# A change to a kernel

A Trainium2 kernel in Tile for eight cores. Each change is traced through the code before it is run; then its result is given, and at the end why.

## The inputs

From the reference program:

~~~python
kernel_name = 'mk_seq_postln_d1_jaxref_r4_cd425a'
~~~

The reference program's inputs, by name, type and shape, before any split over the cores:

~~~text
L0_attn_x: bfloat16 [8, 512, 256]
L0_attn_ln_w: bfloat16 [2, 256]
L0_attn_ln_b: bfloat16 [2, 256]
L0_attn_in_proj_w: bfloat16 [2, 1160, 256]
L0_attn_conv_w: bfloat16 [2, 640, 4]
L0_attn_conv_b: bfloat16 [2, 640]
L0_attn_dt_bias: bfloat16 [2, 8]
L0_attn_A_log: bfloat16 [2, 8]
L0_attn_D: bfloat16 [2, 8]
L0_attn_rms_w: bfloat16 [2, 512]
L0_attn_out_proj_w: bfloat16 [2, 256, 512]
L0_ffn_gate_w: bfloat16 [256, 8]
L0_ffn_gate_b: bfloat16 [8]
L0_ffn_w1: bfloat16 [8, 256, 2048]
L0_ffn_b1: bfloat16 [8, 2048]
L0_ffn_w2: bfloat16 [8, 1024, 256]
L0_ffn_b2: bfloat16 [8, 256]
~~~

## The kernel

This version passes the check below.

~~~python
import concourse.bass as bass
from concourse import mybir
from concourse import replica_groups as rg
F32 = mybir.dt.float32
F16 = mybir.dt.float16
BF16 = mybir.dt.bfloat16
ALU = mybir.AluOpType
ACT = mybir.ActivationFunctionType
EPS = 1e-5
CAP = 192
PRIO = 400
def input_shard_spec():
    return {"L0_attn_x": (("core_a", "core_b", "hbm"), None, None)}
def kernel(tc, ins, outs):
    nc = tc.nc
    V, S, G, T = nc.vector, nc.scalar, nc.gpsimd, nc.tensor
    out = outs[0]
    P = 128
    x_d = ins["L0_attn_x"]
    from contextlib import ExitStack
    with ExitStack() as es:
        cst = es.enter_context(tc.sbuf_pool(name="cst", bufs=1))
        sm = es.enter_context(tc.sbuf_pool(name="sm", bufs=2))
        aes = ExitStack()
        aw = aes.enter_context(tc.sbuf_pool(name="aw", bufs=1))
        wp = aes.enter_context(tc.sbuf_pool(name="wp", bufs=1))
        wk2 = aes.enter_context(tc.sbuf_pool(name="wk2", bufs=2))
        wk4 = aes.enter_context(tc.sbuf_pool(name="wk4", bufs=4))
        wk3 = aes.enter_context(tc.sbuf_pool(name="wk3", bufs=3))
        psM = aes.enter_context(tc.psum_pool(name="psM", bufs=2))
        psE = aes.enter_context(tc.psum_pool(name="psE", bufs=2))
        psS = aes.enter_context(tc.psum_pool(name="psS", bufs=1))
        xb = cst.tile([P, 4, 256], BF16, name="xb")
        nc.sync.dma_start(xb[:], x_d[0].rearrange("(c p) d -> p c d", p=P))
        wn, wdt, won = [], [], []
        rows = aw.tile([26, P], BF16, name="rows")
        cwr = aw.tile([10, 512], BF16, name="cwr")
        dtbr = aw.tile([1, 16], BF16, name="dtbr")
        AD = aw.tile([P, 2, 16], BF16, name="AD")
        def load_w(l):
            w_d = ins["L0_attn_in_proj_w"]
            wn.append(wp.tile([P, 9, 256], BF16, name=f"wn{l}"))
            wdt.append(wp.tile([8, 256], BF16, name=f"wdt{l}"))
            won.append(wp.tile([P, 2, 512], BF16, name=f"won{l}"))
            nc.sync.dma_start(wn[l][:, 4:9, :], w_d[l, 512:1152, :].rearrange("(j p) d -> p j d", p=P))
            nc.sync.dma_start(wdt[l][:], w_d[l, 1152:1160, :])
            nc.sync.dma_start(wn[l][:, 0:4, :], w_d[l, 0:512, :].rearrange("(j p) d -> p j d", p=P))
            nc.sync.dma_start(won[l][:], ins["L0_attn_out_proj_w"][l].rearrange("(j p) d -> p j d", p=P))
        nc.scalar.dma_start(rows[10:14, :], ins["L0_attn_ln_w"][:, :].rearrange("l (j p) -> (l j) p", p=P))
        nc.scalar.dma_start(rows[14:18, :], ins["L0_attn_ln_b"][:, :].rearrange("l (j p) -> (l j) p", p=P))
        nc.scalar.dma_start(rows[0:10, :], ins["L0_attn_conv_b"][:, :].rearrange("l (j p) -> (l j) p", p=P))
        nc.scalar.dma_start(rows[18:26, :], ins["L0_attn_rms_w"][:, :].rearrange("l (j p) -> (l j) p", p=P))
        nc.gpsimd.dma_start(cwr[:], ins["L0_attn_conv_w"][:, :, :].rearrange("l (j p) k -> (l j) (p k)", p=P))
        load_w(0)
        nc.gpsimd.dma_start(dtbr[:], ins["L0_attn_dt_bias"][:, :].rearrange("(o l) h -> o (l h)", o=1))
        nc.gpsimd.dma_start(AD[:, 0, :], ins["L0_attn_A_log"][:, :].flatten().partition_broadcast(P))
        nc.gpsimd.dma_start(AD[:, 1, :], ins["L0_attn_D"][:, :].flatten().partition_broadcast(P))
        load_w(1)
        gwb = cst.tile([P, 2, 8], BF16, name="gwb")
        nc.sync.dma_start(gwb[:], ins["L0_ffn_gate_w"][:, :].rearrange("(k p) e -> p k e", p=P))
        gbb = cst.tile([1, 8], BF16, name="gbb")
        nc.sync.dma_start(gbb[:], ins["L0_ffn_gate_b"][:].rearrange("(o e) -> o e", o=1))
        b1b = cst.tile([P, P], BF16, name="b1b")
        nc.sync.dma_start(b1b[:], ins["L0_ffn_b1"][:, :].rearrange("e (j p) -> (e j) p", p=P))
        b2b = cst.tile([8, 256], BF16, name="b2b")
        nc.sync.dma_start(b2b[:], ins["L0_ffn_b2"][:, :])
        w1s, w2s = [], []
        def load_expert(e, pool):
            w = pool.tile([P, 2, 2048], BF16, name=f"w1_{e}")
            nc.sync.dma_start(w[:], ins["L0_ffn_w1"][e].rearrange("(k p) f -> p k f", p=P))
            w1s.append(w)
            w = pool.tile([P, 8, 256], BF16, name=f"w2_{e}")
            nc.sync.dma_start(w[:], ins["L0_ffn_w2"][e].rearrange("(k p) f -> p k f", p=P))
            w2s.append(w)
        for e in range(6):
            load_expert(e, cst)
        nc.scalar.preload_act_table_set("natural_log_exp_and_others")
        wz = cst.tile([P, 256], F16, name="wz")
        V.memset(wz[:], 1.0)
        ones = cst.tile([P, P], F16, name="ones")
        V.memset(ones[:], 1.0)
        nhalf = cst.tile([P, 4], F32, name="nhalf")
        V.memset(nhalf[:], -0.5)
        epsT = cst.tile([P, 1], F32, name="epsT")
        V.memset(epsT[:], EPS)
        def sel(nm, op, pat, base, cm, dt=F16):
            t = cst.tile([P, P], dt, name=nm)
            G.affine_select(out=t[:], in_=ones[:], pattern=pat, compare_op=op, fill=0.0, base=base, channel_multiplier=cm)
            return t
        identb = sel("identb", ALU.is_equal, [[-1, P]], 0, 1, BF16)
        ident = sel("ident", ALU.is_equal, [[-1, P]], 0, 1)
        tri_inc = sel("tri_inc", ALU.is_ge, [[1, P]], 0, -1)
        tri_gt = sel("tri_gt", ALU.is_gt, [[-1, P]], 0, 1)
        tri_lt = sel("tri_lt", ALU.is_gt, [[1, P]], 0, -1)
        iotai = cst.tile([P, CAP], mybir.dt.int32, name="iotai")
        G.iota(iotai[:], pattern=[[1, CAP]], base=1, channel_multiplier=0)
        iota = cst.tile([P, CAP], F16, name="iota")
        G.tensor_copy(iota[:], iotai[:])
        gw = cst.tile([P, 2, 8], F16, name="gw")
        G.tensor_copy(gw[:], gwb[:])
        b1 = cst.tile([P, 8, 16], F32, name="b1")
        b2 = cst.tile([8, 256], F16, name="b2")
        G.tensor_copy(b2[:], b2b[:])
        vec = aw.tile([P, 26], F32, name="vec")
        cwf = aw.tile([P, 4, 10], F32, name="cwf")
        Aneg = aw.tile([P, 16], F32, name="Aneg")
        Dp = aw.tile([P, 2, 4], F32, name="Dp")
        BTs = []
        for i in range(2):
            t = aw.tile([P, 256], F16, name=f"BT{i}")
            V.memset(t[64:128, :], 0.0)
            BTs.append(t)
        pres = []
        for l in range(2):
            t = aw.tile([P, 5, 516], F16, name=f"pre{l}")
            V.memset(t[:, :, 0:4], 0.0)
            pres.append(t)
        WT = [aw.tile([P, 2, 1160], F16, name=f"WT{l}") for l in range(2)]
        WoT = [aw.tile([P, 4, 256], F16, name=f"WoT{l}") for l in range(2)]
        dconv = [aw.tile([P, 5, 4, P], F16, name=f"dconv{l}") for l in range(2)]
        dD = [aw.tile([P, 4, P], F16, name=f"dD{l}") for l in range(2)]
        def warm(ps, n, rhs=None):
            for _ in range(n):
                T.matmul(ps[:, 256:512], wz[:, 0:128], wz[:] if rhs is None else rhs, start=False, stop=True, skip_group_check=True)
        def prep_vec():
            ps = psM.tile([P, 26], BF16, name="mm", tag="mm")
            T.transpose(ps[:], rows[:], identb[0:26, 0:26])
            V.tensor_copy(vec[:], ps[:])
        def prep_cw():
            ps = psM.tile([P, 4, 10], BF16, name="mm", tag="mm")
            for k in range(4):
                T.transpose(ps[:, k, :], cwr[:].rearrange("r (p k) -> r k p", k=4)[:, k, :], identb[0:10, 0:10])
            V.tensor_copy(cwf[:], ps[:])
        def prep_b1():
            ps = psM.tile([P, P], BF16, name="mm", tag="mm")
            T.transpose(ps[:], b1b[:], identb[:])
            V.tensor_copy(b1[:].rearrange("p e j -> p (e j)"), ps[:])
        def prep_AD():
            S.activation(Aneg[:], AD[:, 0, :], ACT.Exp)
            G.tensor_scalar(Aneg[:], Aneg[:], -1.0, None, ALU.mult)
            for l in range(2):
                for hh in range(2):
                    G.tensor_copy(Dp[64 * hh:64 * hh + 64, l, :], AD[64 * hh:64 * hh + 64, 1, :].rearrange("p (l q two) -> p l q two", l=2, two=2)[:, l, :, hh])
        def prep_xbc(l):
            for k in range(2):
                ps = psM.tile([P, 5, P], BF16, name="mm", tag="mm")
                for j in range(5):
                    T.transpose(ps[:, j, :], wn[l][:, 4 + j, k * P:(k + 1) * P], identb[:])
                S.copy(WT[l][:, k, 512:1152], ps[:].rearrange("p a b -> p (a b)"))
            ps = psM.tile([P, 2, 8], BF16, name="mm", tag="mm")
            for k in range(2):
                T.transpose(ps[:, k, :], wdt[l][:, k * P:(k + 1) * P], identb[0:8, 0:8])
            S.copy(WT[l][:, :, 1152:1160], ps[:])
        def prep_z(l):
            for k in range(2):
                ps = psM.tile([P, 4, P], BF16, name="mm", tag="mm")
                for j in range(4):
                    T.transpose(ps[:, j, :], wn[l][:, j, k * P:(k + 1) * P], identb[:])
                S.copy(WT[l][:, k, 0:512], ps[:].rearrange("p a b -> p (a b)"))
        def prep_o(l):
            ps = psM.tile([P, 4, 256], BF16, name="mm", tag="mm")
            for j in range(4):
                for m in range(2):
                    T.transpose(ps[:, j, m * P:(m + 1) * P], won[l][:, m, j * P:(j + 1) * P], identb[:])
            for j in range(4):
                V.tensor_scalar(WoT[l][:, j, :], ps[:, j, :], vec[:, 18 + 4 * l + j:19 + 4 * l + j], None, ALU.mult)
        def prep_dconv(l, eng):
            for j in (4, 0, 1, 2, 3):
                for k in range(4):
                    eng.tensor_scalar(dconv[l][:, j, k, :], ident[:], cwf[:, k, 5 * l + j:5 * l + j + 1], None, ALU.mult)
        def prep_dD(l, eng):
            for j in range(4):
                eng.tensor_scalar(dD[l][:, j, :], ident[:], Dp[:, l, j:j + 1], None, ALU.mult)
        x1T = cst.tile([P, 2, 512], F16, name="x1T")
        hn = [cst.tile([P, 4, 256], F32, name=f"hn{l}") for l in range(2)]
        hx = cst.tile([P, 4, 256], F32, name="hx")
        hs = [xb, hn[0]]
        res = [xb, hx]
        x1h = cst.tile([P, 4, 256], F16, name="x1h")
        Ps0 = cst.tile([P, 4, 2 * CAP], F16, name="Ps0")
        xg0 = cst.tile([P, 2, 2 * CAP], F16, name="xg0")
        gmv = cst.tile([P, 4, 2], F32, name="gmv")
        grs = cst.tile([P, 4], F32, name="grs")
        lg = cst.tile([P, 4, 8], F32, name="lg")
        m8 = cst.tile([P, 4, 8], F32, name="m8")
        mk = cst.tile([P, 4, 8], F16, name="mk")
        posm = cst.tile([P, 4, 8], F32, name="posm")
        st = {}
        def ln2(src, c0, dst, tag, pool):
            bs = sm.tile([P, 2, 6], F32, name="bs" + tag)
            mv = sm.tile([P, 2, 2], F32, name="mv" + tag)
            rs = sm.tile([P, 2], F32, name="rs" + tag)
            for c in range(2):
                V.bn_stats(bs[:, c, :], src[:, c0 + c, :])
                V.bn_aggr(mv[:, c, :], bs[:, c, :])
            if pool:
                V.tensor_scalar(rs[:], mv[:, :, 1], EPS, None, ALU.add)
                G.tensor_tensor(rs[:], rs[:], nhalf[:, 0:2], ALU.pow)
            else:
                S.activation(rs[:], mv[:, :, 1], ACT.Ln, bias=epsT[:])
                S.activation(rs[:], rs[:], ACT.Exp, scale=-0.5)
            for c in range(2):
                V.tensor_scalar(dst(c), src[:, c0 + c, :], mv[:, c, 0:1], rs[:, c:c + 1], ALU.subtract, ALU.mult)
        def A_steps(l, g):
            D = st[(l, g)] = {}
            c0 = 2 * g
            def a0():
                u = D["u"] = wk2.tile([P, 2, 256], F16, name="u")
                ln2(hs[l], c0, lambda c: u[:, c, :], "a", (l, g) == (1, 1))
            def a1():
                uT = D["uT"] = wk2.tile([P, 2, 256], F16, name="uT")
                pst = psM.tile([P, 4, 2, P], F16, name="mm", tag="mm")
                ps = pst[:, 0:2]
                if (l, g) != (0, 0):
                    for k in range(6):
                        T.transpose(pst[:, 3, 1, :], ident[:], ident[:])
                if (l, g) == (1, 1):
                    for k in range(12):
                        T.transpose(pst[:, 3, 1, :], st[(1, 0)]["E"][:, 1, 0, :], ident[:])
                for k in range(2):
                    for c in range(2):
                        T.transpose(ps[:, k, c, :], D["u"][:, c, k * P:(k + 1) * P], ident[:])
                for k in range(2):
                    w, b = vec[:, 10 + 2 * l + k:11 + 2 * l + k], vec[:, 14 + 2 * l + k:15 + 2 * l + k]
                    if (k == 0 and (l, g) != (1, 0)) or (l, g) == (1, 1):
                        V.tensor_scalar(uT[:, k, :], ps[:, k].rearrange("p c t -> p (c t)"), w, b, ALU.mult, ALU.add)
                    else:
                        S.activation(uT[:, k, :], ps[:, k].rearrange("p c t -> p (c t)"), ACT.Identity, bias=b, scale=w)
            def a2():
                pst = psS.tile([P, 512], F32, name="sm", tag="sm")
                ps = pst[:, 0:16].rearrange("p (c h) -> p c h", c=2)
                for c in range(2):
                    T.matmul(ps[:, c, :], ones[0:1, :], dtbr[:, 8 * l:8 * l + 8], start=(c == 0), stop=False, skip_group_check=True)
                    for k in range(2):
                        T.matmul(ps[:, c, :], D["uT"][:, k, c * P:(c + 1) * P], WT[l][:, k, 1152:1160], start=False, stop=(k == 1), skip_group_check=True)
                D["pdt"] = ps
            def a2s():
                ps = D["pdt"]
                ab = sm.tile([P, 2, 8], F32, name="ab")
                S.activation(ab[:], ps, ACT.Abs)
                S.activation(ab[:], ab[:], ACT.Exp, scale=-1.0)
                S.activation(ab[:], ab[:], ACT.Ln, bias=1.0)
                dt = D["dt"] = wk2.tile([P, 2, 8], F32, name="dt")
                V.scalar_tensor_tensor(dt[:], ps, 0.0, ab[:], ALU.max, ALU.add)
                dA = sm.tile([P, 2, 8], F32, name="dA")
                V.tensor_tensor(dA[:], dt[:], Aneg[:, 8 * l:8 * l + 8].unsqueeze(1).broadcast_to([P, 2, 8]), ALU.mult)
                dAh = D["dAh"] = wk2.tile([P, 2, 8], F16, name="dAh")
                V.tensor_scalar(dAh[:], dA[:], -30000.0, None, ALU.max)
                Wt = D["Wt"] = [wk3.tile([P, 8, P], F16, name="Wt") for _ in range(2)]
                for c in range(2):
                    for eng, o in ((V, slice(0, 4)), (G, slice(4, 8))):
                        eng.tensor_tensor(Wt[c][:, o], tri_inc[:].unsqueeze(1).broadcast_to([P, 4, P]),
                                          dAh[:, c, o].unsqueeze(2).broadcast_to([P, 4, P]), ALU.mult)
            def a3(js):
                def f():
                    ps = psM.tile([P, 2, 256], F32, name="mm", tag="mm")
                    n = len(js)
                    for i, j in enumerate(js):
                        for k in range(2):
                            T.matmul(ps[:, i, :], WT[l][:, k, 512 + j * P:512 + (j + 1) * P], D["uT"][:, k, :], start=(i == 0 and k == 0), stop=(k == 1), skip_group_check=True)
                    (S.copy if (js[0] == 0 and (l, g) != (1, 1)) or (l, g) == (1, 0) else V.tensor_copy)(pres[l][:, js[0]:js[0] + n, 4 + 256 * g:260 + 256 * g], ps[:, 0:n, :])
                return f
            def a4():
                ps = psS.tile([P, 2, 8], F32, name="sm", tag="sm")
                T.matmul(ps[:].rearrange("p c h -> p (c h)"), tri_gt[:], D["dAh"][:].rearrange("p c h -> p (c h)"), start=True, stop=True)
                de = D["de"] = wk2.tile([P, 2, 8], F16, name="de")
                S.activation(de[:], ps[:], ACT.Exp)
                D["L"] = [wk4.tile([P, 8, P], F16, name="L") for _ in range(2)]
                D["E"] = wk2.tile([P, 2, 4, P], F16, name="E")
                D["El"] = wk2.tile([P, 2, 4, 1], F32, name="El")
            def a5(c, q):
                def f():
                    ps = psE.tile([P, 4, P], F32, name="pe", tag="pe")
                    T.matmul(ps[:], tri_gt[:], D["Wt"][c][:, 4 * q:4 * q + 4, :], start=True, stop=True)
                    S.activation(D["L"][c][:, 4 * q:4 * q + 4, :], ps[:], ACT.Exp)
                return f
            def a5e(c):
                def f():
                    ps = psE.tile([P, 4, P], F32, name="pe", tag="pe")
                    for hh in range(2):
                        T.matmul(ps[64 * hh:64 * hh + 64], ones[:, 0:64], D["Wt"][c][:].rearrange("p (q two) t -> p q two t", two=2)[:, :, hh, :], start=True, stop=True, skip_group_check=True)
                    S.activation(D["E"][:, c], ps[:], ACT.Exp)
                    S.activation(D["El"][:, c], ps[:, :, P - 1:P], ACT.Exp)
                return f
            def a6(js):
                def f():
                    if js[0] == 4:
                        D["xT"] = wk2.tile([P, 4, 256], F16, name="xT")
                        D["CC"] = wk2.tile([P, 256], F16, name="CC")
                        D["BT"] = BTs[g]
                    ps = psM.tile([P, 2, 256], F32, name="mm", tag="mm")
                    for i, j in enumerate(js):
                        for k in range(4):
                            T.matmul(ps[:, i, :], dconv[l][:, j, k, :], pres[l][:, j, 256 * g + 1 + k:256 * g + 257 + k], start=(i == 0 and k == 0), stop=(k == 3), skip_group_check=True)
                    for i, j in enumerate(js):
                        cb = vec[:, 5 * l + j:5 * l + j + 1]
                        if j < 4:
                            S.activation(D["xT"][:, j, :], ps[:, i, :], ACT.Silu, bias=cb)
                        else:
                            S.activation(D["BT"][0:64, :], ps[0:64, i, :], ACT.Silu, bias=cb[0:64])
                            S.activation(D["CC"][64:128, :], ps[64:128, i, :], ACT.Silu, bias=cb[64:128])
                            V.tensor_copy(D["CC"][0:64, :], D["CC"][64:128, :])
                return f
            def a7(jp):
                def f():
                    if jp == 0:
                        D["zs"] = wk2.tile([P, 4, 256], F16, name="zs")
                    ps = psM.tile([P, 2, 256], F32, name="mm", tag="mm")
                    for i in range(2):
                        j = 2 * jp + i
                        for k in range(2):
                            T.matmul(ps[:, i, :], WT[l][:, k, j * P:(j + 1) * P], D["uT"][:, k, :], start=(i == 0 and k == 0), stop=(k == 1), skip_group_check=True)
                    S.activation(D["zs"][:, 2 * jp:2 * jp + 2, :], ps[:], ACT.Silu)
                return f
            def hp(f):
                def g():
                    with tc.high_priority(offset=PRIO):
                        f()
                return g
            H = dict(ln=hp(a0), uT=hp(a1), dt=hp(a2), sp=hp(a2s), p4=a3((4,)), p01=a3((0, 1)), p23=a3((2, 3)), de=a4)
            C = dict(L=[a5(0, 0), a5(0, 1), a5(1, 0), a5(1, 1)], E=[a5e(0), a5e(1)], bc=a6((4,)), x=[a6((0, 1)), a6((2, 3))], z=[a7(0), a7(1)])
            return H, C
        def B_pre(l, g):
            D = st[(l, g)]
            def p0():
                px = psS.tile([P, 2, 4, P], F16, name="px", tag="px")
                for cc in range(2):
                    for j in range(4):
                        T.transpose(px[:, cc, j, :], D["xT"][:, j, cc * P:cc * P + P], ident[:])
                pb = psS.tile([P, 2, P], F16, name="pbt", tag="sm")
                for cc in range(2):
                    T.transpose(pb[:, cc, :], D["BT"][:, cc * P:cc * P + P], ident[:])
                xdt = D["xdt"] = wk2.tile([P, 2, 8, 64], F16, name="xdt")
                Bt = D["Bt"] = wk2.tile([P, 2, 64], F16, name="Bt")
                S.copy(Bt[:], pb[:, :, 0:64])
                D["xdd"] = []
                for cc in range(2):
                    V.tensor_tensor(xdt[:, cc], px[:, cc].rearrange("p a (b q) -> p (a b) q", q=64),
                                    D["dt"][:, cc, :].unsqueeze(2).broadcast_to([P, 8, 64]), ALU.mult)
                    if 2 * g + cc < 3:
                        xdd = wk2.tile([P, 8, 64], F16, name="xdd")
                        G.tensor_tensor(xdd[:], xdt[:, cc], D["de"][:, cc, :].unsqueeze(2).broadcast_to([P, 8, 64]), ALU.mult)
                        D["xdd"].append(xdd)
            def p1():
                pg = psS.tile([P, 2, P], F32, name="pg", tag="pb")
                for cc in range(2):
                    T.matmul(pg[:, cc, :], D["BT"][:, cc * P:cc * P + P], D["CC"][:, cc * P:cc * P + P], start=(cc == 0), stop=True, skip_group_check=True)
                Gm = wk2.tile([P, 2, P], F16, name="Gm")
                V.tensor_tensor(Gm[:], pg[:], tri_inc[:].unsqueeze(1).broadcast_to([P, 2, P]), ALU.mult)
                D["M"] = []
                for cc in range(2):
                    M = wk2.tile([P, 8, P], F16, name="M")
                    V.tensor_tensor(M[:], D["L"][cc][:], Gm[:, cc, :].unsqueeze(1).broadcast_to([P, 8, P]), ALU.mult)
                    D["M"].append(M)
                    if 2 * g + cc > 0:
                        (G if (l, g) == (1, 1) else V).tensor_tensor(D["E"][:, cc], D["E"][:, cc], D["CC"][:, cc * P:cc * P + P].unsqueeze(1).broadcast_to([P, 4, P]), ALU.mult)
            return [p0, p1]
        def B_steps(l, g, cc):
            D = st[(l, g)]
            c = 2 * g + cc
            cs = slice(cc * P, cc * P + P)
            R = {}
            def b2():
                py = R["py"] = (psE.tile([P, 4, P], F32, name="pe", tag="pe") if (g, cc) == (1, 1) else psS.tile([P, 4, P], F32, name="py", tag="py"))
                for q in range(4):
                    T.matmul(py[:, q, :], dD[l][:, q, :], D["xT"][:, q, cs], start=(q == 0), stop=False, skip_group_check=True)
                if c > 0:
                    S0 = st[(l, "S")]
                    for h in range(8):
                        o = slice((h % 2) * 64, (h % 2) * 64 + 64)
                        T.matmul(py[o, h // 2, :], S0[o, h // 2, :], D["E"][o, cc, h // 2, :], start=False, stop=False, skip_group_check=True)
            def b3():
                py = R["py"]
                for h in range(8):
                    o = (h % 2) * 64
                    T.matmul(py[o:o + 64, h // 2, :], D["xdt"][:, cc, h, :], D["M"][cc][:, h, :], start=False, stop=True, skip_group_check=True)
                if cc == 0:
                    D["yz"] = wk2.tile([P, 4, 256], F16, name="yz")
                if c < 3:
                    pS = psS.tile([P, 4, 64], F32, name="pb", tag="pb")
                    for hh in range(2):
                        T.matmul(pS[64 * hh:64 * hh + 64], D["Bt"][:, cc, :], D["xdd"][cc][:].rearrange("p (q two) x -> p q two x", two=2)[:, :, hh, :], start=True, stop=True, skip_group_check=True)
                    Sn = wk2.tile([P, 4, 64], F16, name="Sn")
                    if c == 0:
                        V.tensor_copy(Sn[:], pS[:])
                    else:
                        tmp = wk2.tile([P, 4, 64], F32, name="tmp")
                        (G if l == 1 else V).tensor_tensor(tmp[:], st[(l, "S")][:], D["El"][:, cc].broadcast_to([P, 4, 64]), ALU.mult)
                        V.tensor_tensor(Sn[:], pS[:], tmp[:], ALU.add)
                    st[(l, "S")] = Sn
                V.tensor_tensor(D["yz"][:, :, cs], py[:], D["zs"][:, :, cs], ALU.mult)
                sq = R["sq"] = wk2.tile([P, 4, P], BF16, name="sq")
                if (l, g) == (1, 1):
                    S.activation(sq[:], D["yz"][:, :, cs], ACT.Square)
                else:
                    V.tensor_tensor(sq[:], D["yz"][:, :, cs], D["yz"][:, :, cs], ALU.mult)
            def b4():
                pqt = psS.tile([P, 512], F32, name="sm", tag="sm")
                pq = pqt[:, 0:1]
                if l == 1 or c == 3:
                    warm(pqt, 4)
                for j in range(4):
                    T.matmul(pq, R["sq"][:, j, :], ones[:, 0:1], start=(j == 0), stop=(j == 3), skip_group_check=True)
                rr = sm.tile([P, 1], F32, name="rr")
                V.tensor_scalar(rr[:], pq, 1.0 / 512.0, EPS, ALU.mult, ALU.add)
                G.tensor_tensor(rr[:], rr[:], nhalf[:, 0:1], ALU.pow)
                po = psS.tile([P, 256], F32, name="pb", tag="pb")
                for j in range(4):
                    T.matmul(po[:], D["yz"][:, j, cs], WoT[l][:, j, :], start=(j == 0), stop=(j == 3))
                V.scalar_tensor_tensor(hn[l][:, c, :], po[:], rr[:], res[l][:, c, :], ALU.mult, ALU.add)
                if l == 0:
                    G.tensor_tensor(hx[:, c, :], hn[0][:, c, :], xb[:, c, :], ALU.add)
            return [b2, b3, b4]
        def G_steps(c):
            ya = hn[1][:, c, :]
            def g0():
                bs = sm.tile([P, 6], F32, name="gbs")
                V.bn_stats(bs[:], ya)
                V.bn_aggr(gmv[:, c, :], bs[:])
                S.activation(grs[:, c:c + 1], gmv[:, c, 1:2], ACT.Ln, bias=epsT[:])
                S.activation(grs[:, c:c + 1], grs[:, c:c + 1], ACT.Exp, scale=-0.5)
                V.tensor_scalar(x1h[:, c, :], ya, gmv[:, c, 0:1], grs[:, c:c + 1], ALU.subtract, ALU.mult)
            def g1():
                ps = psE.tile([P, 8, P], F16, name="pe", tag="pe")
                for k in range(6):
                    T.transpose(ps[:, 7, :], ident[:], ident[:])
                for k in range(2):
                    T.transpose(ps[:, k, :], x1h[:, c, k * P:(k + 1) * P], ident[:])
                (S.copy if c > 1 else V.tensor_copy)(x1T[:, :, c * P:(c + 1) * P], ps[:, 0:2, :])
                pgt = psM.tile([P, 512], F32, name="mm", tag="mm")
                pg = pgt[:, 0:8]
                T.matmul(pg, ones[0:1, :], gbb[:], start=True, stop=False, skip_group_check=True)
                warm(pgt, 3)
                for k in range(2):
                    T.matmul(pg, x1T[:, k, c * P:(c + 1) * P], gw[:, k, :], start=False, stop=(k == 1), skip_group_check=True)
                st[("pg", c)] = pg
            def g2():
                pg = st[("pg", c)]
                V.max(m8[:, c, :], pg)
                V.tensor_scalar(mk[:, c, :], pg, m8[:, c, 1:2], None, ALU.is_ge)
                ppt = psS.tile([P, 512], F32, name="px", tag="px")
                pp = ppt[:, 0:8]
                warm(ppt, 3)
                for i in range(c):
                    T.matmul(pp, ones[:], mk[:, i, :], start=(i == 0), stop=False, skip_group_check=True)
                T.matmul(pp, tri_lt[:], mk[:, c, :], start=(c == 0), stop=True, skip_group_check=True)
                V.scalar_tensor_tensor(posm[:, c, :], pp, 1.0, mk[:, c, :], ALU.add, ALU.mult)
                for i in range(2):
                    V.tensor_scalar(Ps0[:, c, i * CAP:(i + 1) * CAP], iota[:], posm[:, c, i:i + 1], None, ALU.is_equal)
                if c == 0:
                    st["gat"] = [psS.tile([P, 512], F32, name="py", tag="py"), psS.tile([P, 512], F32, name="pb", tag="pb")]
                for k in range(2):
                    T.matmul(st["gat"][k][:, 0:2 * CAP], x1h[:, c, k * P:(k + 1) * P], Ps0[:, c, :], start=(c == 0), stop=(c == 3), skip_group_check=True)
                if c == 3:
                    fin = psE.tile([P, 512], F32, name="pe", tag="pe")
                    for n, rhs in ((8, mk[:, 3, :].unsqueeze(1).broadcast_to([P, 16, 8])), (5, Ps0[:, 3, 0:P])):
                        for _ in range(n):
                            T.matmul(fin[:, 0:P], wz[:, 0:P], rhs, start=True, stop=True, skip_group_check=True)
                if c == 3:
                    silu_set()
                    V.tensor_copy(xg0[:, 0, :], st["gat"][0][:, 0:2 * CAP])
                    S.copy(xg0[:, 1, :], st["gat"][1][:, 0:2 * CAP])
                V.tensor_copy(lg[:, c, :], pg)
            return [g0, g1, g2]
        def merge(a, b):
            i = 0
            for n, f in enumerate(a):
                f()
                while i < len(b) and (i + 1) * len(a) <= (n + 1) * len(b):
                    b[i]()
                    i += 1
            for f in b[i:]:
                f()
        def exp_set():
            nc.scalar.preload_act_table_set("natural_log_exp_and_others")
        def silu_set():
            nc.scalar.preload_act_table_set("silu_and_others")
        def run(*fs):
            for f in fs:
                f()
        order = tc.manual_schedule(engines={mybir.EngineType.Activation})
        with order:
            (H0, C0), (H1, C1) = A_steps(0, 0), A_steps(0, 1)
            wps = psS.tile([P, 512], F32, name="py", tag="py")
            T.matmul(wps[:], ones[:], wz[:, 0:1].broadcast_to([P, 512]), start=True, stop=True, skip_group_check=True)
            warm(wps, 18)
            H0["ln"]()
            warm(wps, 6, st[(0, 0)]["u"][:, 0, :])
            prep_vec()
            prep_cw()
            H1["ln"]()
            H0["uT"]()
            warm(wps, 6, st[(0, 0)]["uT"][:, 0, :])
            prep_AD()
            prep_xbc(0)
            run(H0["dt"], H0["sp"], H0["p4"], H0["p01"], H0["p23"], H0["de"])
            prep_dconv(0, V)
            prep_dD(0, V)
            prep_z(0)
            run(H1["uT"], *C0["L"][:2], H1["dt"], *C0["L"][2:], *C0["E"], H1["sp"], H1["p4"], H1["p01"], H1["p23"], H1["de"])
            prep_xbc(1)
            run(silu_set, C0["bc"], *C0["x"], *C0["z"], exp_set)
            prep_o(0)
            Bp, B0, B1 = B_pre(0, 0), B_steps(0, 0, 0), B_steps(0, 0, 1)
            run(*C1["L"][:2], Bp[0], *C1["L"][2:], Bp[1], *C1["E"], silu_set, *B0[:2], C1["bc"], B0[2], *B1[:2], *C1["x"], B1[2], *C1["z"], exp_set)
            prep_dconv(1, V)
            prep_dD(1, V)
            (H2, C2), (H3, C3) = A_steps(1, 0), A_steps(1, 1)
            Bp, B0, B1 = B_pre(0, 1), B_steps(0, 1, 0), B_steps(0, 1, 1)
            run(H2["ln"], Bp[0], Bp[1], H2["uT"], B0[0], H2["dt"], H2["sp"], B0[1], H2["p4"], H2["p01"], H2["p23"], H2["de"], B0[2], *B1)
            run(*C2["L"], *C2["E"], H3["ln"], H3["uT"], H3["dt"], H3["sp"], H3["p4"], H3["p01"], H3["p23"], H3["de"])
            prep_z(1)
            run(silu_set, C2["bc"], *C2["x"], *C2["z"], exp_set)
            prep_o(1)
            prep_b1()
            Bp, B0, B1 = B_pre(1, 0), B_steps(1, 0, 0), B_steps(1, 0, 1)
            run(*C3["L"][:2], Bp[0], *C3["L"][2:], Bp[1], *C3["E"], silu_set, *B0[:2], C3["bc"], B0[2], *B1[:2], *C3["x"])
            Bp3, B2, B3 = B_pre(1, 1), B_steps(1, 1, 0), B_steps(1, 1, 1)
            Gs = [G_steps(c) for c in range(4)]
            run(Bp3[0], B1[2], *C3["z"], exp_set)
            run(Bp3[1], Gs[0][0], Gs[1][0], B2[0], B2[1], B3[0], B3[1], B2[2], B3[2])
            run(*Gs[0][1:], *Gs[1][1:])
            for i in range(3):
                run(Gs[2][i], Gs[3][i])
        aes.close()
        wk = es.enter_context(tc.sbuf_pool(name="moe", bufs=1))
        wk2 = es.enter_context(tc.sbuf_pool(name="moe2", bufs=2))
        wk3 = es.enter_context(tc.sbuf_pool(name="moe3", bufs=4))
        psH = es.enter_context(tc.psum_pool(name="psH", bufs=4))
        psG = es.enter_context(tc.psum_pool(name="psG", bufs=2))
        psO = es.enter_context(tc.psum_pool(name="psO", bufs=1))
        for e in (6, 7):
            load_expert(e, wk)
        Ps = [Ps0] + [wk.tile([P, 4, 2 * CAP], F16, name=f"Ps{p}") for p in range(1, 4)]
        Pw = [wk.tile([P, 4, 2 * CAP], F16, name=f"Pw{p}") for p in range(4)]
        def slots(p):
            for c in range(4):
                for i in range(2):
                    e = 2 * p + i
                    V.tensor_scalar(Ps[p][:, c, i * CAP:(i + 1) * CAP], iota[:], posm[:, c, e:e + 1], None, ALU.is_equal)
        def wslots(p):
            for c in range(4):
                for i in range(2):
                    e = 2 * p + i
                    G.tensor_scalar(Pw[p][:, c, i * CAP:(i + 1) * CAP], iota[:], posm[:, c, e:e + 1], Wg[:, c, e:e + 1], ALU.is_equal, ALU.mult)
        acct = [psO.tile([P, 2, 256], F32, name=f"acc{g}") for g in range(2)]
        acc = [acct[c // 2][:, c % 2, :] for c in range(4)]
        xgs, pts, ats, yws = {}, {}, {}, {}
        def gather(p):
            xg = wk2.tile([P, 2, 2 * CAP], F16, name="xg")
            for k in range(2):
                ps = psG.tile([P, 2 * CAP], F32, name="gt", tag="gt")
                for c in range(4):
                    T.matmul(ps[:], x1h[:, c, k * P:(k + 1) * P], Ps[p][:, c, :], start=(c == 0), stop=(c == 3))
                (V.tensor_copy if k == 0 else S.copy)(xg[:, k, :], ps[:])
            xgs[p] = xg
        def ptrans(p):
            pt = wk2.tile([P, 3, 4, P], F16, name="pt")
            for hf in range(2):
                ps = psG.tile([P, 6, P], F16, name="gt", tag="gt")
                for i in range(6):
                    b, c = divmod(hf * 6 + i, 4)
                    T.transpose(ps[:, i, :], Pw[p][:, c, b * P:(b + 1) * P], ident[:])
                (V.tensor_copy if hf == 0 else S.copy)(pt[:].rearrange("p b c t -> p (b c) t")[:, hf * 6:hf * 6 + 6, :], ps[:])
            pts[p] = pt
        def w1(p, i, fs):
            e = 2 * p + i
            if p not in ats:
                ats[p] = wk2.tile([P, 8, 2 * CAP], BF16, name="at")
            o = slice(i * CAP, (i + 1) * CAP)
            for f in fs:
                ps = psH.tile([P, 2, CAP], F32, name="h", tag="h")
                for g in range(2):
                    col = (1 - g) * 1024 + f * P
                    for k in range(2):
                        T.matmul(ps[:, g, :], w1s[e][:, k, col:col + P], xgs[p][:, k, o], start=(g == 0 and k == 0), stop=(k == 1), skip_group_check=True)
                sg = wk3.tile([P, CAP], BF16, name="sg")
                S.activation(sg[:], ps[:, 0, :], ACT.Silu, bias=b1[:, e, 8 + f:9 + f])
                V.scalar_tensor_tensor(ats[p][:, f, o], ps[:, 1, :], b1[:, e, f:f + 1], sg[:], ALU.add, ALU.mult)
        def w2(p, last=False):
            yw = wk2.tile([P, 3, 256], BF16, name="yw")
            at = ats[p]
            for b in range(3):
                ps = psH.tile([P, 256], F32, name="y", tag="h")
                if b == 1:
                    for i in range(2):
                        for f in range(8):
                            T.matmul(ps[64 * i:64 * i + 64, :], at[:, f, P + 64 * i:P + 64 * i + 64], w2s[2 * p + i][:, f, :],
                                     start=(f == 0), stop=(f == 7), skip_group_check=True)
                else:
                    for f in range(8):
                        T.matmul(ps[:], at[:, f, b * P:(b + 1) * P], w2s[2 * p + b // 2][:, f, :], start=(f == 0), stop=(f == 7))
                (V.tensor_copy if b == 1 else S.copy)(yw[:, b, :], ps[:])
            yws[p] = yw
        def scatter(p):
            order = [(b, c) for b in range(3) for c in range(4)]
            if p == 3:
                order = [(0, 0), (0, 1), (1, 0), (1, 1), (0, 2), (2, 0), (2, 1), (0, 3), (1, 2), (1, 3), (2, 2), (2, 3)]
            for b, c in order:
                T.matmul(acc[c], pts[p][:, b, c, :], yws[p][:, b, :], start=False, stop=(p == 3 and b == 2), skip_group_check=True)
        with tc.manual_schedule(engines={mybir.EngineType.PE, mybir.EngineType.Activation, mybir.EngineType.Pool}):
            xgs[0] = xg0
            for c in range(4):
                T.matmul(acc[c], ident[:], x1h[:, c, :], start=(c % 2 == 0), stop=False, skip_group_check=True)
            mid = sm.tile([P, 4, 1], F32, name="mid")
            V.tensor_tensor(mid[:], m8[:, :, 0:1], m8[:, :, 1:2], ALU.add)
            ex = sm.tile([P, 4, 8], F32, name="ex")
            V.scalar_tensor_tensor(ex[:], mid[:].broadcast_to([P, 4, 8]), -0.5, lg[:], ALU.mult, ALU.add)
            S.activation(ex[:], ex[:], ACT.Tanh)
            V.tensor_scalar(ex[:], ex[:], 0.5, 0.5, ALU.mult, ALU.add)
            Wg = sm.tile([P, 4, 8], F32, name="Wg")
            V.tensor_tensor(Wg[:], ex[:], mk[:], ALU.mult)
            Wgh = sm.tile([P, 4, 8], F16, name="Wgh")
            V.tensor_copy(Wgh[:], Wg[:])
            ppt = psG.tile([P, 512], F32, name="pp", tag="gt")
            pp = ppt[:, 0:8]
            for c in range(4):
                T.matmul(pp, ones[:], mk[:, c, :], start=(c == 0), stop=(c == 3), skip_group_check=True)
            mxf = sm.tile([P, 1], F32, name="mxf")
            V.tensor_reduce(mxf[:], pp, mybir.AxisListType.X, ALU.max)
            mxi = sm.tile([P, 1], mybir.dt.int32, name="mxi")
            V.tensor_copy(mxi[:], mxf[:])
            wslots(0)
            slots(1)
            pwt = psG.tile([8, 4, P], F16, name="pwt", tag="gt")
            w1(0, 0, range(0, 2))
            for c in range(4):
                T.transpose(pwt[:, c, :], Wgh[:, c, :], ident[:])
            WgT = sm.tile([8, 4, P], F16, name="WgT")
            S.copy(WgT[:], pwt[:])
            w1(0, 0, range(2, 4))
            for c in range(4):
                T.matmul(acc[c], WgT[:, c, :], b2[:], start=False, stop=False, skip_group_check=True)
            for p in range(4):
                w1(p, 0, range(4, 8))
                if p == 0:
                    over = nc.values_load(mxi[0:1, 0:1], min_val=0, max_val=512)
                w1(p, 1, range(0, 4))
                if p < 3:
                    gather(p + 1)
                w1(p, 1, range(4, 8))
                ptrans(p)
                if p < 3:
                    if p < 2:
                        slots(p + 2)
                    wslots(p + 1)
                if p == 3:
                    nc.scalar.preload_act_table_set("natural_log_exp_and_others")
                w2(p)
                if p < 3:
                    w1(p + 1, 0, range(0, 4))
                scatter(p)
            with tc.If(over > CAP):
                Wov = wk.tile([P, 4, 8], F32, name="Wov")
                V.tensor_scalar(Wov[:], posm[:], float(CAP), None, ALU.is_gt)
                V.tensor_tensor(Wov[:], Wov[:], Wg[:], ALU.mult)
                for e in range(8):
                    for c in range(4):
                        at = wk.tile([P, 8, P], BF16, name="ato")
                        for f in range(8):
                            ps = psH.tile([P, 2, P], F32, name="h", tag="h")
                            for g in range(2):
                                col = (1 - g) * 1024 + f * P
                                for k in range(2):
                                    T.matmul(ps[:, g, :], w1s[e][:, k, col:col + P], x1T[:, k, c * P:(c + 1) * P], start=(g == 0 and k == 0), stop=(k == 1), skip_group_check=True)
                            sg = wk3.tile([P, P], BF16, name="sg")
                            S.activation(sg[:], ps[:, 0, :], ACT.Silu, bias=b1[:, e, 8 + f:9 + f])
                            V.scalar_tensor_tensor(at[:, f, :], ps[:, 1, :], b1[:, e, f:f + 1], sg[:], ALU.add, ALU.mult)
                        ps = psH.tile([P, 256], F32, name="y", tag="h")
                        for f in range(8):
                            T.matmul(ps[:], at[:, f, :], w2s[e][:, f, :], start=(f == 0), stop=(f == 7))
                        yo = wk.tile([P, 256], F32, name="yo")
                        V.tensor_scalar(yo[:], ps[:], Wov[:, c, e:e + 1], None, ALU.mult)
                        V.tensor_tensor(acc[c], acc[c], yo[:], ALU.add)
                nc.scalar.preload_act_table_set("natural_log_exp_and_others")
        obs = [wk.tile([P, 256], BF16, name=f"ob{c}") for c in range(4)]
        every = [wk.tile([P, 8, 256], BF16, name=f"every{c}") for c in range(4)]
        bs, mv, rs = ([wk.tile([P, n], F32, name=f"o{t}{c}") for c in range(4)] for n, t in ((6, "bs"), (2, "mv"), (1, "rs")))
        with tc.manual_schedule(engines={mybir.EngineType.DVE, mybir.EngineType.Activation}):
            for g in range(2):
                for c in (2 * g, 2 * g + 1):
                    V.bn_stats(bs[c][:], acc[c])
                    V.bn_aggr(mv[c][:], bs[c][:])
                    S.activation(rs[c][:], mv[c][:, 1:2], ACT.Ln, bias=epsT[:])
                    S.activation(rs[c][:], rs[c][:], ACT.Exp, scale=-0.5)
                for c in (2 * g, 2 * g + 1):
                    V.tensor_scalar(obs[c][:], acc[c], mv[c][:, 0:1], rs[c][:], ALU.subtract, ALU.mult)
        o_d = out[:, :, :].rearrange("r (c p) d -> p r c d", p=P)
        with tc.collective(replica_groups=[list(range(8))], shared_outs=[t[:] for t in every], sems=4) as cc:
            for arm in tc.SwitchCoreId([mybir.EngineType.Pool, mybir.EngineType.SP, mybir.EngineType.Activation], n=128):
                rank = arm.logical % 8
                base = arm.logical - rank
                root = rg.PhysicalAddress.from_phys(rg.logical_to_physical_core_id(base))
                for c in range(4):
                    cc.remote_dma(every[c][:, rank, :], obs[c][:], remote_sem=cc.sems[c],
                                  pid=root.pnc, routing_id=root.rid, dma_engine_mask=rg.get_dma_mask_from_physical(arm.pa.phys, root.phys))
                if rank == 0:
                    total = sum(rg.get_dma_mask_from_physical(rg.logical_to_physical_core_id(base + r), root.phys).bit_count() for r in range(8))
                    for c in range(4):
                        cc.wait_inc(cc.sems[c], total, acquire=[every[c][:]])
                        (nc.sync if c % 2 == 0 else nc.scalar).dma_start(out=o_d[:, :, c, :], in_=every[c][:])
~~~

## The check

Each version is built for the chip and then run in the instruction-level simulator with its race detector on. The run must end, and the outputs must be finite and agree with the reference within bounds. A version can fail by a data race, a semaphore race, a deadlock, NaN or inf, wrong values, a read of memory that it has not written, or a refusal by the build. The simulator fills memory that was never written with NaN and refuses most reads of bytes that still belong to an earlier tile. Tile gives a tile its slot at its first write; tiles of one tag take their slots in the order in which the code first writes them, while other ready work may be reordered; a deadlock over slots is found when the kernel is built.

## Change 1, to the kernel above

~~~diff
--- before.py
+++ after.py
@@ -203,13 +203,14 @@
                 V.tensor_scalar(dst(c), src[:, c0 + c, :], mv[:, c, 0:1], rs[:, c:c + 1], ALU.subtract, ALU.mult)
         def A_steps(l, g):
             D = st[(l, g)] = {}
+            hps, hpt = (psE, "pe") if (l, g) == (1, 1) else (psM, "mm")
             c0 = 2 * g
             def a0():
                 u = D["u"] = wk2.tile([P, 2, 256], F16, name="u")
                 ln2(hs[l], c0, lambda c: u[:, c, :], "a", (l, g) == (1, 1))
             def a1():
                 uT = D["uT"] = wk2.tile([P, 2, 256], F16, name="uT")
-                pst = psM.tile([P, 4, 2, P], F16, name="mm", tag="mm")
+                pst = hps.tile([P, 4, 2, P], F16, name=hpt, tag=hpt)
                 ps = pst[:, 0:2]
                 if (l, g) != (0, 0):
                     for k in range(6):
@@ -253,7 +254,7 @@
                                           dAh[:, c, o].unsqueeze(2).broadcast_to([P, 4, P]), ALU.mult)
             def a3(js):
                 def f():
-                    ps = psM.tile([P, 2, 256], F32, name="mm", tag="mm")
+                    ps = hps.tile([P, 2, 256], F32, name=hpt, tag=hpt)
                     n = len(js)
                     for i, j in enumerate(js):
                         for k in range(2):
@@ -327,7 +328,7 @@
                 for cc in range(2):
                     for j in range(4):
                         T.transpose(px[:, cc, j, :], D["xT"][:, j, cc * P:cc * P + P], ident[:])
-                pb = psS.tile([P, 2, P], F16, name="pbt", tag="sm")
+                pb = psS.tile([P, 2, P], F16, name="pbt", tag="py" if (l, g) == (1, 0) else "sm")
                 for cc in range(2):
                     T.transpose(pb[:, cc, :], D["BT"][:, cc * P:cc * P + P], ident[:])
                 xdt = D["xdt"] = wk2.tile([P, 2, 8, 64], F16, name="xdt")
@@ -508,13 +509,15 @@
             (H2, C2), (H3, C3) = A_steps(1, 0), A_steps(1, 1)
             Bp, B0, B1 = B_pre(0, 1), B_steps(0, 1, 0), B_steps(0, 1, 1)
             run(H2["ln"], Bp[0], Bp[1], H2["uT"], B0[0], H2["dt"], H2["sp"], B0[1], H2["p4"], H2["p01"], H2["p23"], H2["de"], B0[2], *B1)
-            run(*C2["L"], *C2["E"], H3["ln"], H3["uT"], H3["dt"], H3["sp"], H3["p4"], H3["p01"], H3["p23"], H3["de"])
             prep_z(1)
-            run(silu_set, C2["bc"], *C2["x"], *C2["z"], exp_set)
             prep_o(1)
+            run(*C2["L"], *C2["E"], silu_set)
+            Bp, B0, B1 = B_pre(1, 0), B_steps(1, 0, 0), B_steps(1, 0, 1)
+            with tc.manual_schedule(engines={mybir.EngineType.PE}):
+                run(C2["bc"], C2["x"][0], H3["ln"], H3["uT"], C2["x"][1], C2["z"][0], H3["dt"], C2["z"][1])
+                run(Bp[0], exp_set, H3["sp"], H3["p4"], H3["p01"], H3["p23"], H3["de"])
+            run(Bp[1], *C3["L"], *C3["E"], silu_set, *B0[:2], C3["bc"], B0[2], *B1[:2], *C3["x"])
             prep_b1()
-            Bp, B0, B1 = B_pre(1, 0), B_steps(1, 0, 0), B_steps(1, 0, 1)
-            run(*C3["L"][:2], Bp[0], *C3["L"][2:], Bp[1], *C3["E"], silu_set, *B0[:2], C3["bc"], B0[2], *B1[:2], *C3["x"])
             Bp3, B2, B3 = B_pre(1, 1), B_steps(1, 1, 0), B_steps(1, 1, 1)
             Gs = [G_steps(c) for c in range(4)]
             run(Bp3[0], B1[2], *C3["z"], exp_set)
~~~

### Trace

1. Hunks in order.
 - `hps, hpt = (psE, "pe") if (l, g) == (1, 1) else (psM, "mm")`: the pool and tag for the A-phase head of (1,1).
 - a1: `pst` [P,4,2,P] F16 takes that pool. For (1,1) this is tag pe, two slots.
 - a3: `ps` [P,2,256] F32 takes it too, which covers p4, p01 and p23.
 - p0: `pb` [P,2,P] F16 uses tag py for (1,0) and sm otherwise (psS, one slot each).
 - Main order: prep_z(1) and prep_o(1) move ahead of C2["L"]. The C2 convolutions and z, H3, and Bp[0] of (1,0) interleave under a nested `manual_schedule` for PE. Bp[1] now precedes C3["L"], and prep_b1 moves later.

2. Sizes and banks. The pe tile in a1 is 4·2·128·2 = 2048 B, and in a3 it is 2·256·4 = 2048 B, so each is one bank. `pb` is 512 B in the py bank. The tags stay mm×2, pe×2, sm, px, pb and py, which is 8 banks as before.

3. Legal engines for the new pe reads. In a1, `or (l, g) == (1, 1)` sends both k to `V.tensor_scalar`. In a3, js[0]=0 with (1,1) fails the first clause and (1,0) fails the second, so `V.tensor_copy` is chosen. The Trainium skill's PSUM page bars GpSimd from PSUM, and none of these readers is GpSimd. This closes.

4. Does the single sm slot form a cycle? `H3["dt"]` writes pdt in sm, and its readers are in `H3["sp"]`: `S.activation(ab[:], ps, ACT.Abs)` and the `V.scalar_tensor_tensor`. Bp[0] of (1,0) sits between them. With pb in sm, PE would wait at the pb transposes for pdt's release. ACT, in code order, would wait at `S.copy(Bt[:], pb[:, :, 0:64])` before reaching Abs, which closes a cycle. The hunk puts pb in py, so this cycle is gone. The other steps between dt and sp are C2["z"][1] (mm), px (px) and `exp_set`; none uses sm. After sp comes a4's sm tile, whose predecessor pdt has been read. Before dt, the last sm tile is the pqt of B1 (0,1), read by `V.tensor_scalar(rr[:], pq, ...)` earlier in the code.

5. Does py now block? The previous py holder is B0 of (0,1): g=1, cc=0, so the pe branch `(g, cc) == (1, 1)` is not taken. Its last reader is the yz multiply in B0[1]. B1 of (0,1) uses pe. pb then takes py, S.copy reads it, and the next py is b2 of (1,0,0) in `*B0[:2]`, after Bp[0] and Bp[1]. The order is pb, py(1,0,0), py(1,0,1), py(1,1,0), then gat[0]. Every release comes earlier in the code than the next first write.

6. The pe ring of two. In code order: B1's py of (0,1), four C2 L tiles, two C2 E tiles, H3 uT, p4, p01, p23, then four C3 L and two C3 E tiles. H3 uT needs C2 E[0] free; its readers are the two Exps into E and El, which ACT issues before `silu_set`. p4 needs C2 E[1] free. p01 needs uT free, through its two DVE reads. p23 needs p4 free, through its DVE copy. C3 L[0] needs p01's copy. No pe tile is held across a later pe first write that its own reader depends on.

7. The mm ring of two under fixed PE order. prep_z gives two tiles and prep_o one, followed by bc, x0, x1, z0 and z1. Each is drained inside its own function. ACT order is the prep_z copies, the L and E Exps, the Silus of bc, x0, x1, z0, z1, then S.copy Bt, then the sp chain. PE order in the block agrees with it: bc, x0, uT, x1, z0, dt, z1, px/pb, p4, p01, p23, a4. Each mm tile is drained inside its own function and both queues follow one code order, so for the mm slots neither waits on a later item of the other. DVE alone drains uT and the p tiles, and its inputs come from earlier code.

8. Is anything read before it is written? C2["z"] reads `WT[l][:, k, j * P:...]` for columns 0:512, which prep_z(1) writes earlier. `st[(1, 0)]["E"][:, 1, 0, :]` in H3 uT is written by `C2["E"]`, and the in-place multiply on E in Bp[1] comes later. H3 ln reads hn[0] chunks 2 and 3, written by B0[2] and B1[2] of (0,1). Bp[0] reads xT (x0, x1), BT (bc), and dt and de (H2). C3["L"] needs the Wt tiles from sp and the list `D["L"]` made in a4; both precede. b3 reads zs, written by z0 and z1. b4 reads WoT[1], written by prep_o(1).

9. Does H3 overwrite `pres[1]` while C2 reads it? For g=0, the convolution slice is 1+k to 257+k, so at k=3 it spans columns 4..259. H3 writes 260..515. They are disjoint.

10. SBUF rings.
 - Wt has three slots and two tiles per phase. Tiles 7 and 8, from H3 sp, replace tiles 4 and 5. Tile 4 is (0,1) c=1, long read; tile 5 is (1,0) c=0, read by C2 L and E before the block.
 - L has four slots: (1,1) replaces (0,1), which was read in Bp[1] of (0,1).
 - uT, dt, dAh, xT and zs have two slots: each use replaces the tile two phases back, and those are finished.
 - xdd: (1,0)'s tiles are numbers 4 and 5, replacing 2 and 3, read in B1 (0,0) and B0 (0,1).
 - E of (1,1) replaces E of (0,1), last read in b2 of B1 (0,1).

11. Written-bits. Does pb's move leave stale bits for py? b2 issues `start=(q == 0)` over all 128 partitions, which by the Trainium skill's PSUM page clears the whole bank. The sm warm tile in b4 writes columns 256:512 with start=False before the start. Other sm tiles touch only low columns, and each earlier pqt's j==0 start clears the bits its own warm set, so no accumulation onto old bytes arises. In the pe slots, every a3 and a5 tile begins with a start. a5e starts separately on each 64-partition half, which lie in different quadrants. The dummy transposes to `pst[:, 3, 1, :]` lie outside the read range `pst[:, 0:2]`.

12. Activation tables. `silu_set` precedes bc, x and z. H3 ln for (1,1) takes the pow path, so it adds no Ln or Exp there. S.copy Bt follows the Silus. `exp_set` then precedes Abs, Exp and Ln in sp and the C3 Exps, and the next `silu_set` precedes C3["bc"]. The order is consistent if ACT stays in code order.

13. Nested `manual_schedule`. Whether the inner engine set adds to or replaces the outer one is not printed. If ACT became free inside, data and slot dependencies would still order its accesses, so no race follows from the lines shown. prep_b1 in its later place uses mm, reads b1b, and writes b1, which is first read in w1.

14. Weighing. No fault was met. The riskiest new access is pb in Bp[0] while pdt holds sm; `tag="py" if (l, g) == (1, 0) else "sm"` closes it, since py is free from B0[1] of (0,1) until b2. The remaining doubt is how the builder treats the nested order. The forecast is a pass.

Verdict before the run: it passes the check (chance of passing: 83 in 100).

### Result

The version passed the check.

## Why change 1 passed

A near version deadlocked:

~~~text
concourse.bass_interp.DeadlockException: Deadlock detected!
Tile pbt_1137 (needed by I-1138, InstMatmult from kernel.py::333) is waiting for a slot of tag 'sm' of pool 'psS' (bufs=1); all of that tag's slots are held by sm_1115.
If the tiles on a line above must be live at the same time, raise bufs= for their tag or give some of them another tag.
Core 0, ins I-1139, InstMatmult from kernel.py::333 deadlocked waiting for instruction I-1138, InstMatmult from kernel.py::333 to start in instruction I-1139
Core 0, ins I-1142, InstTensorCopy from kernel.py::336 deadlocked waiting for instruction I-1139, InstMatmult from kernel.py::333 to complete in instruction I-1142
[cut]
~~~

From that version to this one:

~~~diff
--- before.py
+++ after.py
@@ -329,5 +329,5 @@
                     for j in range(4):
                         T.transpose(px[:, cc, j, :], D["xT"][:, j, cc * P:cc * P + P], ident[:])
-                pb = psS.tile([P, 2, P], F16, name="pbt", tag="sm")
+                pb = psS.tile([P, 2, P], F16, name="pbt", tag="py" if (l, g) == (1, 0) else "sm")
                 for cc in range(2):
                     T.transpose(pb[:, cc, :], D["BT"][:, cc * P:cc * P + P], ident[:])
~~~

The delicate place is `Bp[0]` of (1,0), which now runs between `H3["dt"]` and `H3["sp"]`. `H3["dt"]` first-writes the pdt tile in psS tag `sm`, a single slot. Its readers, `S.activation(ab[:], ps, ACT.Abs)` and the `V.scalar_tensor_tensor` on `ps`, come only in `H3["sp"]`. With `pb` also in `sm`, its transposes need that slot first. `S.copy(Bt[:], pb[:, :, 0:64])` stands before Abs in an Activation queue held to code order by `tc.manual_schedule(engines={mybir.EngineType.Activation})`. So Abs waits behind the copy, the copy waits for the transposes, and the transposes wait for Abs to free pdt.

The near version shows this: `pbt_1137` waits for a slot of tag 'sm', held by `sm_1115`, the pdt tile of `H3["dt"]`. The numbers between the two tiles, 1116 to 1136, are 21: six matmuls of `H3["dt"]`, the mm tile of `C2["z"][1]` with its four matmuls and one Silu, and the px tile with its eight transposes. I-1142, the `S.copy` into Bt, waits for I-1139, the second pb transpose.

The line `tag="py" if (l, g) == (1, 0) else "sm"` breaks the cycle. Tag `py` was last held by `B0` of (0,1), whose reader `D["yz"][:, :, cs]` multiply is in `B0[1]`; `B1` there takes `pe`. The next `py` tile is `b2` of `B0` of (1,0), after both `Bp` steps. The rule, from the message: a tag's later tile waits while earlier tiles hold all of its slots.

On a chip. No chip run of this version is shown, and a pass in the simulator leaves that open.

The trace in hindsight. The forecast was right, and step 4 decided it: it predicted the cycle that the near version's message reports. Step 5 closed the new tag.

Step 11 holds: the warm in b4, which runs under `if l == 1 or c == 3`, writes columns 256:512, and the j==0 start that follows it clears the whole bank's bits. The pdt tile's first matmul has `start=(c == 0)` as well.

Step 10's numbers hold on recount: Wt tiles 7 and 8 replace 4 and 5, xdd 4 and 5 replace 2 and 3.

Step 13 rested on unseen behaviour of nested `manual_schedule`; the pass settles that this build accepts it and finds no deadlock. The near version's deadlock fits the outer Activation order staying in force inside the nested block, since otherwise nothing printed would keep Abs from running before the copy.

To carry over. When a step that allocates from a one-slot tag is moved between another tile's write and its reads, check whether its own drain is queued ahead of those reads on an engine held to code order.
